# A change to a kernel

A Trainium2 kernel in raw Bass. Each change is traced through the code before it is run; then its result is given, and at the end why.

## The inputs

The reference program's inputs, by name, type and shape:

~~~text
x: float32 [16, 128, 256]
ctx_1024: float32 [16, 128, 256]
L0_xattn_wq: float32 [256, 256]
L0_xattn_bq: float32 [256]
L0_xattn_wk: float32 [256, 256]
L0_xattn_bk: float32 [256]
L0_xattn_wv: float32 [256, 256]
L0_xattn_bv: float32 [256]
L0_ffn_Wg: float32 [256, 8]
L0_ffn_bg: float32 [8]
L0_ffn_W1: float32 [8, 256, 1024]
L0_ffn_b1: float32 [8, 1024]
L0_ffn_W2: float32 [8, 1024, 256]
L0_ffn_b2: float32 [8, 256]
~~~

## The kernel

This version passes the check below. Parts that the changes do not touch are left out, as marked.

~~~python
from contextlib import ExitStack
import concourse.bass as bass
from concourse import mybir
P = 128
ALU = mybir.AluOpType
ACT = mybir.ActivationFunctionType
AX_X = mybir.AxisListType.X
F32 = mybir.dt.float32
F16 = mybir.dt.float16
BF16 = mybir.dt.bfloat16
I32 = mybir.dt.int32
def build_xattn_moe(nc, x, ctx_in, wq, bq, wk, bk, wv, bv, wg, bg, w1, b1, w2, b2, out):
    NB, S, D = x.shape
    NE, _, F = w1.shape
    HEADS = 16
    HD = D // HEADS
    DC = D // P
# ... lines 18 to 22 left out
    U = 4
    NU = NB // U
    N = NB * S
    TPE = N // P
    ITEM = 2 * P
    ROW = D + NE
    SKIP = 2 * N
    SCALE = 1.0 / HD ** 0.5
    TOPK = 2
    assert S == P and NU >= 2 and NE == 8
    x_v = x.rearrange("b s d -> s b d")
    out_v = out
    out_rows = out.rearrange("b s d -> (b s) d")
    w1_v = w1.rearrange("e (c p) f -> e p c f", p=P)
    w2_v = w2.rearrange("e (c p) d -> e p c d", p=P)
    table = nc.dram_tensor("token_table", [N, ROW], F32).ap()
    table_v = table.rearrange("(b s) d -> b s d", s=S)
    with ExitStack() as stack:
        def sb(name, shape, dt=F32):
            return stack.enter_context(nc.sbuf_tensor(name, shape, dt))
        def sem(name):
            return stack.enter_context(nc.semaphore(name))
        ident = sb("ident", [P, P])
        head_mask = sb("head_mask", [P, HC])
        earlier = sb("earlier", [P, P], BF16)
        ones_bf = sb("ones_bf", [P, P], BF16)
# ... lines 49 to 51 left out
        iota_i = sb("iota_i", [P, P], I32)
        codes_i = sb("codes_i", [P, U, NE], I32)
        tok_i = sb("tok_i", [P, NB], I32)
        tok1 = sb("tok1", [P, NB])
        minus_half = sb("minus_half", [P, NB])
        wq_sb = sb("wq_sb", [P, DC, D])
        wk_sb = sb("wk_sb", [P, DC, D])
        wv_sb = sb("wv_sb", [P, DC, D])
        wg_sb = sb("wg_sb", [P, DC, NE])
        bv_bc = sb("bv_bc", [P, D])
        bg_bc = sb("bg_bc", [P, NE])
        b2_bc = sb("b2_bc", [P, NE, D])
# ... lines 64 to 66 left out
        x_all = sb("x_all", [P, NB, D])
        ctx_sb = sb("ctx_sb", [P, D])
# ... lines 69 to 73 left out
        xn = sb("xn", [P, D])
        xcT = sb("xcT", [P, 2 * DC, P])
# ... lines 76 to 83 left out
        att = sb("att", [P, D])
        x1 = sb("x1", [P, D])
        stats2 = sb("stats2", [P, 6])
        mv2 = sb("mv2", [P, 2])
        vare2 = sb("vare2", [P, 1])
        rstd2 = sb("rstd2", [P, 1])
# ... lines 90 to 95 stand in the diff
        eq = sb("eq", [P, U, NE])
        t4 = sb("t4", [P, 4, U])
        top = sb("top", [P, TOPK, U])
        code = sb("code", [P, TOPK, U])
        onehot = sb("onehot", [P, TOPK, U, NE])
        ohw = sb("ohw", [P, TOPK, U, NE])
        wtop = sb("wtop", [P, TOPK, U])
        cw = sb("cw", [P, U, NE])
        picked = sb("picked", [P, U, NE], BF16)
        before = sb("before", [P, U, NE], BF16)
        run = sb("run", [P, NE], BF16)
        rank = sb("rank", [P, TOPK, U])
        rank_i = sb("rank_i", [P, TOPK, U], I32)
        tile_i = sb("tile_i", [P, TOPK, U], I32)
        slot_i = sb("slot_i", [P, TOPK, U], I32)
        slot_f = sb("slot_f", [P, TOPK, U])
        col_f = sb("col_f", [P, TOPK, U])
        hot_s = sb("hot_s", [P, TOPK * U, P], F16)
        hot_c = sb("hot_c", [P, TOPK * U, P], F16)
        ids = sb("ids", [P, NE * TPE])
        ids_f = sb("ids_f", [P, NE * TPE])
        ids_get = sb("ids_get", [P, NE * TPE], I32)
        ids_put = sb("ids_put", [P, NE * TPE], I32)
        cnt_f = sb("cnt_f", [P, NE])
        cnt_i = sb("cnt_i", [P, NE], I32)
        items = sb("items", [P, NE], I32)
# ... lines 122 to 127 stand in the diff
        rows1 = sb("rows1", [P, ROW])
        rows = [rows0, rows1]
        cw_next = sb("cw_next", [P, 2, NE])
        cw_now = sb("cw_now", [P, 2, NE])
        xT = sb("xT", [P, DC, ITEM])
        hT = sb("hT", [P, FC, ITEM])
        yb = sb("yb", [P, 2, D])
        yw0 = sb("yw0", [P, D])
        yw1 = sb("yw1", [P, D])
# ... lines 137 to 142 stand in the diff
        small_in = sem("bias_rows_loaded")
        bcast_in = sem("broadcast_biases_loaded")
        consts = sem("constants_built")
        pool_step = sem("pool_step")
        bias_ps = sem("biases_transposed")
# ... lines 148 to 151 left out
        xcT_ps = sem("xcT_in_psum")
        xcT_sb = sem("xcT_in_sbuf")
# ... lines 154 to 174 left out
        xn2T_sb = sem("xn2T_in_sbuf")
        lg_ps = sem("logits_in_psum")
        lg_read = sem("logits_read")
        lg_s = sem("logits_shifted")
        ex_s = sem("router_exp_done")
# ... lines 180 to 185 stand in the diff
        ids_s = sem("ids_added")
        run_s = sem("totals_done")
        cnt_ps = sem("counts_in_psum")
        lists = sem("lists_ready")
        w_in = [sem("ffn_weights0_loaded"), sem("ffn_weights1_loaded")]
# ... lines 191 to 193 left out
        xt_sb = sem("item_in_sbuf")
        h_ps = sem("hidden_in_psum")
        h_sb = sem("hidden_in_sbuf")
        y_ps = sem("y_in_psum")
        y_b = sem("y_biased")
# ... lines 199 to 205 stand in the diff
            if not isinstance(value, int):
                if eng.engine not in wait_registers:
                    wait_registers[eng.engine] = eng.alloc_register(f"wait_value_{len(wait_registers)}")
                eng.reg_mov(wait_registers[eng.engine], value)
                value = wait_registers[eng.engine]
            eng.wait_ge(consts, 1)
            eng.wait_ge(signal, value)
        def groups(eng, body):
            body(0, False)
            with eng.Fori(1, NU - 1) as q:
                body(q, False)
            body(NU - 1, True)
        @block.sync
        def _(sp):
            sp.dma_start(x_all[:, 0:U, :], x_v[:, 0:U, :]).then_inc(x_in[0], 16)
            sp.dma_start(ctx_sb[:], ctx_in[0]).then_inc(ctx_s, 16)
            sp.dma_start(x_all[:, U:, :], x_v[:, U:, :]).then_inc(x_in[1], 16)
# ... lines 223 to 228 stand in the diff
                    sp.wait_ge(x1_s, b + 1)
                    sp.dma_start(out_v[bass.ds(b, 1)].rearrange("o s d -> (o s) d"), x1[:]).then_inc(x1_out, 16)
                    sp.wait_ge(xn2_s, b + 1)
                    sp.dma_start(table_v[bass.ds(b, 1), :, 0:D].rearrange("o s d -> (o s) d"),
                                 xn2[:]).then_inc(xn2_out, 16)
                    if not (last and u >= U - 3):
# ... lines 235 to 244 stand in the diff
            sp.wait_ge(lists, 1)
            done = sp.alloc_register("sp_items_done")
            sp.reg_mov(done, 0)
            with sp.Fori(0, NE // 2 - 1) as pair:
                for par in range(2):
                    n = sp.value_load(items[0:1, bass.ds(pair * 2 + par, 1)], min_val=1, max_val=N // ITEM)
                    sp.reg_add(done, done, n)
                    sp.wait_ge(y_ps, sp.snap(done))
                    e = pair * 2 + (par + 2)
                    sp.dma_start(w1_sb[par][:], w1_v[bass.ds(e, 1)].rearrange("o p c f -> (o p) c f")
                                 ).then_inc(w_in[par], 16)
                    sp.dma_start(w2_sb[par][:], w2_v[bass.ds(e, 1)].rearrange("o p c d -> (o p) c d")
                                 ).then_inc(w_in[par], 16)
            for par in range(2):
# ... lines 259 to 267 stand in the diff
                pe.wait_ge(ctx_s, (b + 1) * 16)
                if isinstance(b, int) and b == 0:
                    pass
                else:
                    pe.wait_ge(v_sb, b)
                for j in range(2 * DC):
                    src = xn if j < DC else ctx_sb
                    m = pe.transpose(ps[:, MB, j * P:(j + 1) * P], src[:, (j % DC) * P:(j % DC + 1) * P], ident[:])
                m.then_inc(xcT_ps, 1)
                pe.wait_ge(xcT_sb, b + 1)
                if isinstance(b, int) and b == 0:
                    pe.wait_ge(wts_in, 64)
                for j in range(2 * DC):
                    w = wq_sb if j < DC else wk_sb
                    src = 0 if j < DC else DC
                    for c in range(DC):
                        m = pe.matmul(ps[:, OB, j * P:(j + 1) * P], w[:, c, (j % DC) * P:(j % DC + 1) * P],
                                      xcT[:, src + c, :], start=(c == 0), stop=(c == DC - 1))
                m.then_inc(qk_ps, 1)
                for c in range(DC):
                    m = pe.matmul(ps[:, MB, 0:D], xcT[:, DC + c, :], wv_sb[:, c, :],
                                  start=(c == 0), stop=(c == DC - 1))
                m.then_inc(v_ps, 1)
            def scores(b):
                pe.wait_ge(qk_sb, b + 1)
                for c in range(DC):
                    pe.wait_ge(kmask_s, b * DC + c + 1)
                    for g in range(HC // GH):
                        m = pe.matmul(ps[:, c * (HC // GH) + g, :], qkT[:, c, :],
                                      kmask[:, c, g * GH:(g + 1) * GH, :], start=True, stop=True)
                    m.then_inc(s_ps, 1)
            def turn_probs(b, g):
# ... lines 300 to 302 left out
                elif g == 1 and not (isinstance(b, int) and b == 0):
                    pe.wait_ge(lg_read, b)
                for i in range(GH):
                    m = pe.transpose(ps[:, PT + g % 2, i * P:(i + 1) * P], probs[:, g * GH + i, :], ident[:])
                m.then_inc(pT_ps, 1)
            def times_v(b, g, more1):
                pe.wait_ge(pT_act if g % 2 else pT_dve, b * (NG // 2) + g // 2 + 1)
                if g == 0:
                    pe.wait_ge(v_sb, b + 1)
                    if more1:
                        pe.wait_ge(qk_sb, b + 2)
                for i in range(GH):
                    m = pe.matmul(ps[i * VW:(i + 1) * VW, OB, g * P:(g + 1) * P],
# ... lines 316 to 318 left out
            def body(q, last):
                for u in range(U):
                    b = q * U + u
                    more1 = not (last and u >= U - 1)
                    more2 = not (last and u >= U - 2)
                    turn_probs(b, 0)
                    turn_probs(b, 1)
                    for g in range(NG):
                        times_v(b, g, more1)
                        if g + 2 < NG:
                            turn_probs(b, g + 2)
                    if more1:
                        scores(b + 1)
                    pe.wait_ge(o_sb, b + 1)
                    for g in range(NG):
# ... lines 334 to 339 stand in the diff
                        m = pe.transpose(ps[:, PT + 1, c * P:(c + 1) * P], xn2[:, c * P:(c + 1) * P], ident[:])
                    m.then_inc(xn2T_ps, 1)
                    pe.wait_ge(xn2T_sb, b + 1)
                    for c in range(DC):
# ... lines 344 to 360 stand in the diff
            prep(0)
# ... lines 362 to 367 stand in the diff
            pe.reg_mov(g, 1)
            chunks = pe.alloc_register("pe_chunks")
            pe.reg_mov(chunks, 0)
            def turn_item(k):
                pe.wait_ge(gat, k * 32)
                pe.wait_ge(xt_sb, k)
                for half in range(2):
                    for c in range(DC):
                        m = pe.transpose(ps[:, OB, c * ITEM + half * P:c * ITEM + (half + 1) * P],
                                         rows[half][:, c * P:(c + 1) * P], ident[:])
# ... lines 378 to 380 left out
            with pe.Fori(0, NE // 2) as pair:
                for par in range(2):
                    n = pe.value_load(items[0:1, bass.ds(pair * 2 + par, 1)], min_val=1, max_val=N // ITEM)
                    wait_alone(pe, w_in[par], pair * 32 + 32)
                    with pe.Fori(0, n) as _i:
                        k = pe.snap(g)
                        hc = pe.snap(chunks)
                        pe.wait_ge(xt_sb, k + 1)
                        for f in range(FC):
                            if f >= 4:
                                pe.wait_ge(h_sb, hc + f - 3)
                            for c in range(DC):
                                m = pe.matmul(ps[:, f % 4, 0:ITEM], w1_sb[par][:, c, f * P:(f + 1) * P],
# ... lines 394 to 400 stand in the diff
                                m = pe.matmul(ps[:, PT + half, 0:D], hT[:, f, half * P:(half + 1) * P],
                                              w2_sb[par][:, f, :], start=(f == 0), stop=(f == FC - 1))
                        m.then_inc(y_ps, 1)
                        pe.reg_add(g, g, 1)
                        pe.reg_add(chunks, chunks, FC)
        @block.scalar
        def _(act):
# ... lines 408 to 413 left out
            act.dma_start(wg_sb[:], wg.rearrange("(c p) n -> p c n", p=P)).then_inc(wts_in, 16)
            act.dma_start(bv_bc[:], bv.partition_broadcast(P)).then_inc(bcast_in, 16)
            act.dma_start(bg_bc[:], bg.partition_broadcast(P)).then_inc(bcast_in, 16)
            act.dma_start(b2_bc[:], b2.partition_broadcast(P)).then_inc(bcast_in, 16)
# ... lines 418 to 425 stand in the diff
                                           bias=negmax[:, h:h + 1])
                        if h % GH == GH - 1:
                            m.then_inc(exp_s, 1)
            def body(q, last):
                for u in range(U):
                    b = q * U + u
                    for g in (1, 3):
                        act.wait_ge(pT_ps, b * NG + g + 1)
                        if g == 3:
                            act.wait_ge(pv_s, b * NG + 2)
                        act.copy(pT[:, 1, :, :], ps[:, PT + 1, :].rearrange("p (i n) -> p i n", i=GH)
                                 ).then_inc(pT_act, 1)
# ... lines 438 to 450 stand in the diff
            with act.Fori(0, NE) as e:
                n = act.value_load(items[0:1, bass.ds(e, 1)], min_val=1, max_val=N // ITEM)
                with act.Fori(0, n) as _i:
                    k = act.snap(g)
                    for f in range(FC):
                        act.wait_ge(h_ps, k + f + 1)
                        act.activation(hT[:, f, :], ps[:, f % 4, 0:ITEM], ACT.Gelu_apprx_tanh,
                                       bias=bias_cols[:, bass.ds(e * FC + f, 1)]).then_inc(h_sb, 1)
# ... lines 459 to 465 stand in the diff
                step[0] += 1
                m.then_inc(dve_step, 1)
            def settle(own=False):
                if own:
                    wait_alone(dve, dve_step, base[0] + step[0])
                else:
                    dve.wait_ge(dve_step, base[0] + step[0])
            def ln1_stats(q):
                for u in range(U):
                    did(dve.bn_stats(stats[:, u, :],
                                     x_all[:, bass.ds(q * U + u, 1), :].rearrange("p o d -> p (o d)")))
# ... lines 477 to 480 left out
                did(dve.tensor_copy(mean[:, bass.ds(q * U, U)], mv[:, :, 0:1].rearrange("p b o -> p (b o)")))
                dve.tensor_scalar(vare[:, bass.ds(q * U, U)], mv[:, :, 1:2].rearrange("p b o -> p (b o)"),
                                  1e-5, None, ALU.add).then_inc(stats_done, 1)
            def normalise(b, q):
                dve.wait_ge(rstd_done, q + 1)
                if isinstance(b, int) and b == 0:
                    pass
                else:
                    dve.wait_ge(xcT_ps, b)
# ... lines 490 to 498 stand in the diff
                    dve.wait_ge(s_ps, b * DC)
                    dve.wait_ge(kmask_s, b * DC)
                dve.tensor_tensor(qkT[:], ps[:, OB, :].rearrange("p (j n) -> p j n", j=2 * DC),
                                  bias_cols[:, NE * FC:NBR].unsqueeze(2).to_broadcast([P, 2 * DC, P]),
                                  ALU.add).then_inc(qk_sb, 1)
            def copy_v(b):
                dve.wait_ge(v_ps, b + 1)
                if not (isinstance(b, int) and b == 0):
                    dve.wait_ge(pv_s, b * NG)
                dve.tensor_tensor(v_ext[:, :, 0:HD], ps[:, MB, 0:D].rearrange("p (h n) -> p h n", h=HEADS),
                                  bv_bc[:].rearrange("p (h n) -> p h n", h=HEADS), ALU.add).then_inc(v_sb, 1)
            def row_max(b, c):
                dve.wait_ge(s_ps, b * DC + c + 1)
                if c == 0 and not (isinstance(b, int) and b == 0):
                    dve.wait_ge(exp_s, b * NG)
                nb = HC // GH
                dve.tensor_reduce(negmax[:, c * HC:(c + 1) * HC],
                                  ps[:, c * nb:(c + 1) * nb, :].rearrange("p g (h n) -> p (g h) n", h=GH),
# ... lines 517 to 523 stand in the diff
                for u in range(U):
                    b = q * U + u
                    more1 = not (last and u >= U - 1)
                    more2 = not (last and u >= U - 2)
                    if more2:
                        normalise(b + 2, q if u < U - 2 else q + 1)
                    for g in (0, 2):
                        dve.wait_ge(pT_ps, b * NG + g + 1)
                        if g == 2:
                            dve.wait_ge(pv_s, b * NG + 1)
                        dve.tensor_copy(pT[:, 0, :, :], ps[:, PT, :].rearrange("p (i n) -> p i n", i=GH)
# ... lines 535 to 541 stand in the diff
                    settle()
                    did(dve.tensor_tensor(att[:].rearrange("p (h n) -> p h n", h=HEADS), o_v[:, :, 0:HD],
                                          inv_sum[:].unsqueeze(2).to_broadcast([P, HEADS, HD]), ALU.mult))
                    settle()
                    if not (isinstance(q, int) and q == 0 and u == 0):
                        dve.wait_ge(x1_out, b * 16)
                    dve.tensor_tensor(x1[:], att[:], x_all[:, bass.ds(b, 1), :].rearrange("p o d -> p (o d)"),
                                      ALU.add).then_inc(x1_s, 1)
                    dve.wait_ge(x1_s, b + 1)
                    did(dve.bn_stats(stats2[:], x1[:]))
                    settle(own=True)
# ... lines 553 to 578 stand in the diff
                did(dve.reciprocal(t4[:, 2, :], t4[:, 1, :]))
                settle()
                did(dve.tensor_tensor(pr[:], ex[:], bc(t4[:, 2, :]), ALU.mult))
                settle()
                src = pr
                for k in range(TOPK):
                    did(dve.tensor_reduce(top[:, k, :], src[:], AX_X, ALU.max))
                    settle()
                    did(dve.tensor_tensor(eq[:], src[:], bc(top[:, k, :]), ALU.is_equal))
                    settle()
                    did(dve.tensor_tensor(eq[:], eq[:], codes[:], ALU.mult))
                    settle()
                    did(dve.tensor_reduce(code[:, k, :], eq[:], AX_X, ALU.max))
                    settle()
                    did(dve.tensor_tensor(onehot[:, k], codes[:], bc(code[:, k, :]), ALU.is_equal))
                    settle()
                    if k == 0:
                        did(dve.scalar_tensor_tensor(pr2[:], onehot[:, 0], -2.0, pr[:], ALU.mult, ALU.add))
                        settle()
                        src = pr2
                if not (isinstance(q, int) and q == 0):
                    dve.wait_ge(rank_ps, q)
                did(dve.tensor_tensor(picked[:], onehot[:, 0], onehot[:, 1], ALU.add))
                did(dve.tensor_copy(before[:, 0, :], run[:]))
                settle()
                for u in range(1, U):
# ... lines 605 to 610 stand in the diff
                settle()
                did(dve.reciprocal(t4[:, 2, :], t4[:, 3, :]))
                settle()
                did(dve.tensor_tensor(wtop[:], top[:], t4[:, 2:3, :].to_broadcast([P, TOPK, U]), ALU.mult))
                settle()
                did(dve.tensor_tensor(ohw[:].rearrange("p k u e -> p (k u) e"),
                                      onehot[:].rearrange("p k u e -> p (k u) e"),
                                      wtop[:].rearrange("p k u -> p (k u)").unsqueeze(2).to_broadcast([P, TOPK * U, NE]),
                                      ALU.mult))
                settle()
                if not (isinstance(q, int) and q == 0):
# ... lines 622 to 632 stand in the diff
                settle()
                did(dve.tensor_scalar(tile_i[:], rank_i[:], 7, None, ALU.arith_shift_right))
                did(dve.tensor_scalar(slot_i[:], rank_i[:], P - 1, None, ALU.bitwise_and))
                settle()
                did(dve.tensor_copy(slot_f[:], slot_i[:]))
                did(dve.scalar_tensor_tensor(col_f[:], code[:], -float(TPE), tile_i[:], ALU.mult, ALU.add))
                settle()
                for k in range(TOPK):
                    for u in range(U):
                        dve.tensor_scalar(hot_s[:, k * U + u, :], iota_s[:], slot_f[:, k, u:u + 1], None, ALU.is_equal)
# ... lines 643 to 650 stand in the diff
            settle()
            did(dve.memset(v_ext[:, :, HD:HD + 1], 1.0))
            dve.wait_ge(x_in[0], 16)
            ln1_stats(0)
            dve.wait_ge(bias_ps, 1)
            did(dve.tensor_copy(bias_cols[:], ps[:, PT, 0:NBR]))
            dve.wait_ge(bcast_in, 48)
# ... lines 658 to 670 stand in the diff
            def counted(q, last):
# ... lines 672 to 679 stand in the diff
            dve.wait_ge(cnt_ps, 1)
            dve.wait_ge(run_s, 1)
            did(dve.tensor_scalar(cnt_f[:], ps[:, PT + 1, 0:NE], float(ITEM - 1), None, ALU.add))
            settle()
            did(dve.tensor_copy(cnt_i[:], cnt_f[:]))
            settle()
            did(dve.tensor_scalar(cnt_i[:], cnt_i[:], ITEM.bit_length() - 1, None, ALU.arith_shift_right))
            settle()
            did(dve.tensor_scalar(items[:], cnt_i[:], 1.0, None, ALU.max))
            did(dve.tensor_scalar(ids_get[:], ids[:], -1.0, 0.0, ALU.add, ALU.max))
            did(dve.tensor_scalar(ids_f[:], ids[:], 0.0, float(SKIP), ALU.is_equal, ALU.mult))
            settle()
            did(dve.scalar_tensor_tensor(ids_put[:], ids[:], -1.0, ids_f[:], ALU.add, ALU.add))
            settle()
            for half in range(2):
                did(dve.memset(yw[half][:], 0.0))
            settle()
            dve.memset(cw_now[:], 0.0).then_inc(lists, 1)
            g = dve.alloc_register("dve_item")
            dve.reg_mov(g, 1)
            def take_item(k):
                dve.wait_ge(xt_ps, k)
                for half in range(2):
                    dve.tensor_copy(cw_next[:, half, :], rows[half][:, D:ROW])
# ... lines 704 to 710 stand in the diff
                n = dve.value_load(items[0:1, bass.ds(e, 1)], min_val=1, max_val=N // ITEM)
# ... lines 712 to 718 stand in the diff
                    dve.wait_ge(y_ps, k)
                    for half in range(2):
                        m = dve.tensor_tensor(yb[:, half, :], ps[:, PT + half, 0:D],
# ... lines 722 to 728 stand in the diff
                    m.then_inc(y_s, 1)
                    dve.reg_add(g, g, 1)
        @block.gpsimd
        def _(pool):
            n = [0]
            def did(m):
                n[0] += 1
                m.then_inc(pool_step, 1)
            def settle():
                pool.wait_ge(pool_step, n[0])
            did(pool.memset(ident[:], 0.0))
            did(pool.memset(head_mask[:], SCALE))
            did(pool.memset(ones_bf[:], 1.0))
            did(pool.memset(minus_half[:], -0.5))
            did(pool.iota(iota_i[:], pattern=[[1, P]], base=0, channel_multiplier=0))
            did(pool.iota(codes_i[:], pattern=[[0, U], [-1, NE]], base=NE, channel_multiplier=0))
            did(pool.iota(tok_i[:], pattern=[[P, NB]], base=1, channel_multiplier=1))
            settle()
            did(pool.affine_select(out=ident[:], in_=ident[:], compare_op=ALU.not_equal, fill=1.0, base=0,
                                   pattern=[[-1, P]], channel_multiplier=1))
            did(pool.affine_select(out=earlier[:], in_=ones_bf[:], compare_op=ALU.is_gt, fill=0.0, base=0,
                                   pattern=[[1, P]], channel_multiplier=-1))
            did(pool.affine_select(out=head_mask[:], in_=head_mask[:], compare_op=ALU.is_ge, fill=0.0, base=0,
                                   pattern=[[-HD, HC]], channel_multiplier=1))
            did(pool.tensor_copy(iota_s[:], iota_i[:]))
            did(pool.tensor_copy(codes[:], codes_i[:]))
            did(pool.tensor_copy(tok1[:], tok_i[:]))
            settle()
            did(pool.tensor_scalar(iota_c[:], iota_s[:], -float(NE * TPE), None, ALU.add))
            did(pool.affine_select(out=head_mask[:], in_=head_mask[:], compare_op=ALU.is_ge, fill=0.0, base=HD - 1,
                                   pattern=[[HD, HC]], channel_multiplier=-1))
            settle()
            pool.memset(put_next[:], SKIP).then_inc(consts, 1)
            def ln1_rstd(q):
                pool.wait_ge(stats_done, q + 1)
                pool.tensor_tensor(rstd[:, bass.ds(q * U, U)], vare[:, bass.ds(q * U, U)], minus_half[:, 0:U], ALU.pow
                                   ).then_inc(rstd_done, 1)
            def mask_keys(b):
                pool.wait_ge(qk_sb, b + 1)
                for c in range(DC):
                    pool.tensor_tensor(kmask[:, c, :, :], qkT[:, DC + c:DC + c + 1, :].to_broadcast([P, HC, P]),
                                       head_mask[:].unsqueeze(2).to_broadcast([P, HC, P]), ALU.mult
                                       ).then_inc(kmask_s, 1)
            def body(q, last):
                if not last:
                    ln1_rstd(q + 1)
                for u in range(U):
                    b = q * U + u
                    pool.wait_ge(var2_s, b + 1)
                    pool.tensor_tensor(rstd2[:], vare2[:], minus_half[:, 0:1], ALU.pow).then_inc(rstd2_s, 1)
                    if not (last and u >= U - 2):
                        pool.wait_ge(s_ps, (b + 2) * DC)
                        mask_keys(b + 2)
            ln1_rstd(0)
            mask_keys(0)
            pool.wait_ge(s_ps, DC)
            mask_keys(1)
            groups(pool, body)
            pool.wait_ge(lists, 1)
# ... lines 788 to 794 stand in the diff
                for half in range(2):
# ... lines 796 to 805 stand in the diff
                                            yw[half][:], None, bounds_check=N - 1, oob_is_err=False,
                                            compute_op=ALU.add).then_inc(put_s, 16)
            with pool.Fori(0, NE) as e:
                m = pool.value_load(items[0:1, bass.ds(e, 1)], min_val=1, max_val=N // ITEM)
                with pool.Fori(0, m) as i:
                    k = pool.snap(g)
                    col = e * TPE + i * 2
                    wait_alone(pool, xt_sb, k)
# ... lines 814 to 828 stand in the diff
def kernel(**inputs):
    import numpy as _np
    import concourse.bacc as _bacc
    from concourse import mybir as _mybir
# ... lines 833 to 844 left out
~~~

## The check

Each version is built for the chip and then run in the instruction-level simulator with its race detector on. The run must end, and the outputs must be finite and agree with the reference within bounds. A version can fail by a data race, a semaphore race, a deadlock, NaN or inf, wrong values, a read of memory that it has not written, or a refusal by the build. The simulator fills memory that was never written with NaN and refuses most reads of bytes that still belong to an earlier tile.

## Change 1, to the kernel above

~~~diff
--- before.py
+++ after.py
@@ -90,6 +90,7 @@
         xn2 = sb("xn2", [P, D])
         xn2T = sb("xn2T", [P, DC, P])
         lg = sb("lg", [P, U, NE])
+        lgs = sb("lgs", [P, U, NE])
         ex = sb("ex", [P, U, NE])
         pr = sb("pr", [P, U, NE])
         pr2 = sb("pr2", [P, U, NE])
@@ -122,6 +123,7 @@
         w1_sb = [sb(f"w1_sb{i}", [P, DC, F]) for i in range(2)]
         w2_sb = [sb(f"w2_sb{i}", [P, FC, D]) for i in range(2)]
         get_idx = sb("get_idx", [P, 2], I32)
+        put_new = sb("put_new", [P, 2], I32)
         put_next = sb("put_next", [P, 2], I32)
         put_idx = sb("put_idx", [P, 2], I32)
         rows0 = sb("rows0", [P, ROW])
@@ -137,6 +139,7 @@
         yw = [yw0, yw1]
         ps = stack.enter_context(nc.psum_tensor("ps", [P, 8, 512], F32))
         PT, OB, MB = 4, 6, 7
+        RK = D
         x_in = [sem("x_in_first"), sem("x_in_rest")]
         ctx_s = sem("ctx_loaded")
         wts_in = sem("attn_weights_loaded")
@@ -180,6 +183,7 @@
         cw_s = sem("combine_weights_done")
         cw_out = sem("combine_weights_stored")
         pick_s = sem("choices_done")
+        rank_read = sem("ranks_read")
         rank_ps = sem("ranks_in_psum")
         hot_s_done = sem("onehots_done")
         ids_ps = sem("ids_in_psum")
@@ -199,7 +203,7 @@
         y_s = sem("y_scaled")
         cw_moved = sem("cw_moved")
         put_s = sem("rows_added")
-        pstep2 = sem("pool_step2")
+        put_q = sem("put_queue_moved")
         block = stack.enter_context(nc.Block())
         wait_registers = {}
         def wait_alone(eng, signal, value):
@@ -223,6 +227,10 @@
             for b in range(2):
                 sp.wait_ge(xcT_ps, b + 1)
                 sp.dma_start(ctx_sb[:], ctx_in[b + 1]).then_inc(ctx_s, 16)
+            def store_cw(q):
+                sp.wait_ge(cw_s, q + 1)
+                sp.dma_start(table_v[bass.ds(q * U, U), :, D:ROW].rearrange("b s e -> s b e"),
+                             cw[:]).then_inc(cw_out, 16)
             def body(q, last):
                 for u in range(U):
                     b = q * U + u
@@ -235,10 +243,10 @@
                         sp.wait_ge(xcT_ps, b + 3)
                         sp.dma_start(ctx_sb[:], ctx_in[bass.ds(b + 3, 1)].rearrange("o s d -> (o s) d")
                                      ).then_inc(ctx_s, 16)
-                sp.wait_ge(cw_s, q + 1)
-                sp.dma_start(table_v[bass.ds(q * U, U), :, D:ROW].rearrange("b s e -> s b e"),
-                             cw[:]).then_inc(cw_out, 16)
+                    if u == 3 and not (isinstance(q, int) and q == 0):
+                        store_cw(q - 1)
             groups(sp, body)
+            store_cw(NU - 1)
             sp.wait_ge(x1_out, NB * 16)
             sp.wait_ge(xn2_out, NB * 16)
             sp.wait_ge(cw_out, NU * 16)
@@ -259,9 +267,21 @@
                 n = sp.value_load(items[0:1, NE - 2 + par:NE - 1 + par], min_val=1, max_val=N // ITEM)
                 sp.reg_add(done, done, n)
             total = sp.snap(done)
-            wait_alone(sp, put_s, (total + 1) * 32)
+            wait_alone(sp, put_s, (total + 3) * 32)
         @block.tensor
         def _(pe):
+            def rank_group(q):
+                pe.wait_ge(pick_s, q + 1)
+                rk = ps[:, MB, RK:RK + U * NE]
+                pe.matmul(rk, earlier[:], picked[:].rearrange("p u e -> p (u e)"), start=True, stop=False)
+                pe.matmul(rk, ones_bf[:], before[:].rearrange("p u e -> p (u e)"), start=False, stop=True
+                          ).then_inc(rank_ps, 1)
+            def place_ids(q):
+                pe.wait_ge(hot_s_done, q + 1)
+                for k in range(TOPK * U):
+                    m = pe.matmul(ps[:, MB, 384:512], hot_s[:, k, :], hot_c[:, k, :],
+                                  start=(k == 0), stop=(k == TOPK * U - 1))
+                m.then_inc(ids_ps, 1)
             def prep(b):
                 pe.wait_ge(consts, 1)
                 pe.wait_ge(xn_done, b + 1)
@@ -334,6 +354,10 @@
                         m = pe.transpose(ps[:, PT, g * P:(g + 1) * P], oT_sb[:, g, :], ident[:])
                     m.then_inc(o_ps, 1)
                     if more2:
+                        if u == 2 and not (isinstance(q, int) and q == 0):
+                            pe.wait_ge(rank_read, q)
+                        if u == 3 and not (isinstance(q, int) and q == 0):
+                            pe.wait_ge(ids_s, q)
                         prep(b + 2)
                     pe.wait_ge(xn2_s, b + 1)
                     for c in range(DC):
@@ -344,17 +368,10 @@
                         m = pe.matmul(ps[:, PT + 1, D + u * NE:D + (u + 1) * NE], xn2T[:, c, :], wg_sb[:, c, :],
                                       start=(c == 0), stop=(c == DC - 1))
                     m.then_inc(lg_ps, 1)
-                pe.wait_ge(pick_s, q + 1)
-                rk = ps[:, PT + 1, 320:320 + U * NE]
-                pe.matmul(rk, earlier[:], picked[:].rearrange("p u e -> p (u e)"), start=True, stop=False)
-                pe.matmul(rk, ones_bf[:], before[:].rearrange("p u e -> p (u e)"), start=False, stop=True
-                          ).then_inc(rank_ps, 1)
-                pe.wait_ge(hot_s_done, q + 1)
-                for k in range(TOPK * U):
-                    m = pe.matmul(ps[:, PT + 1, 384:512], hot_s[:, k, :], hot_c[:, k, :],
-                                  start=(k == 0), stop=(k == TOPK * U - 1))
-                m.then_inc(ids_ps, 1)
-                wait_alone(pe, ids_s, q + 1)
+                    if u == 1 and not (isinstance(q, int) and q == 0):
+                        rank_group(q - 1)
+                    if u == 2 and not (isinstance(q, int) and q == 0):
+                        place_ids(q - 1)
             pe.wait_ge(consts, 1)
             pe.wait_ge(small_in, 48)
             pe.transpose(ps[:, PT, 0:NBR], bias_rows[:], ident[0:NBR, 0:NBR]).then_inc(bias_ps, 1)
@@ -362,6 +379,8 @@
             scores(0)
             prep(1)
             groups(pe, body)
+            rank_group(NU - 1)
+            place_ids(NU - 1)
             pe.wait_ge(run_s, 1)
             pe.matmul(ps[:, PT + 1, 0:NE], ones_bf[:], run[:], start=True, stop=True).then_inc(cnt_ps, 1)
             g = pe.alloc_register("pe_item")
@@ -394,7 +413,7 @@
                                               xT[:, c, :], start=(c == 0), stop=(c == DC - 1))
                             m.then_inc(h_ps, 1)
                         turn_item(k + 1)
-                        pe.wait_ge(y_s, k)
+                        pe.wait_ge(y_s, k + 1)
                         for f in range(FC):
                             pe.wait_ge(h_sb, hc + f + 1)
                             for half in range(2):
@@ -418,8 +437,14 @@
             for par in range(2):
                 act.dma_start(w1_sb[par][:], w1_v[par]).then_inc(w_in[par], 16)
                 act.dma_start(w2_sb[par][:], w2_v[par]).then_inc(w_in[par], 16)
-            def exp_probs(b):
-                for c in range(DC):
+            def copy_xcT(b):
+                act.wait_ge(xcT_ps, b + 1)
+                act.copy(xcT[:], ps[:, MB, :].rearrange("p (j n) -> p j n", j=2 * DC)).then_inc(xcT_sb, 1)
+            def router_exp(q):
+                act.wait_ge(lg_s, q + 1)
+                act.activation(ex[:], lgs[:], ACT.Exp).then_inc(ex_s, 1)
+            def exp_probs(b, chunks=range(DC)):
+                for c in chunks:
                     act.wait_ge(max_s, b * DC + c + 1)
                     for h in range(c * HC, (c + 1) * HC):
                         m = act.activation(probs[:, h, :], ps[:, h // GH, (h % GH) * P:(h % GH + 1) * P], ACT.Exp,
@@ -438,13 +463,20 @@
                     act.wait_ge(pv_s, (b + 1) * NG)
                     act.copy(oT_sb[:], ps[:, OB, :].rearrange("p (g n) -> p g n", g=NG)).then_inc(o_sb, 1)
                     if not (last and u >= U - 1):
-                        exp_probs(b + 1)
+                        exp_probs(b + 1, [0])
+                    if not (last and u >= U - 2):
+                        copy_xcT(b + 2)
+                    if not (last and u >= U - 1):
+                        exp_probs(b + 1, range(1, DC))
                     act.wait_ge(xn2T_ps, b + 1)
                     act.copy(xn2T[:], ps[:, PT + 1, 0:D].rearrange("p (c n) -> p c n", c=DC)).then_inc(xn2T_sb, 1)
-                act.wait_ge(lg_s, q + 1)
-                act.activation(ex[:], lg[:], ACT.Exp).then_inc(ex_s, 1)
+                    if u == 0 and not (isinstance(q, int) and q == 0):
+                        router_exp(q - 1)
+            copy_xcT(0)
             exp_probs(0)
+            copy_xcT(1)
             groups(act, body)
+            router_exp(NU - 1)
             g = act.alloc_register("act_chunks")
             act.reg_mov(g, 0)
             act.wait_ge(lists, 1)
@@ -459,7 +491,7 @@
                     act.reg_add(g, g, FC)
         @block.vector
         def _(dve):
-            PER_GROUP = 2 * U + 1 + 4 * U + 33
+            PER_GROUP = 2 * U + 1 + 4 * U + 31
             step = [0]
             base = [0]
             def did(m):
@@ -490,9 +522,6 @@
                 dve.tensor_scalar(xn[:], x_all[:, bass.ds(b, 1), :].rearrange("p o d -> p (o d)"),
                                   mean[:, bass.ds(b, 1)], rstd[:, bass.ds(b, 1)],
                                   ALU.subtract, ALU.mult).then_inc(xn_done, 1)
-            def copy_xcT(b):
-                dve.wait_ge(xcT_ps, b + 1)
-                dve.tensor_copy(xcT[:], ps[:, MB, :].rearrange("p (j n) -> p j n", j=2 * DC)).then_inc(xcT_sb, 1)
             def copy_qk(b):
                 dve.wait_ge(qk_ps, b + 1)
                 if not (isinstance(b, int) and b == 0):
@@ -517,7 +546,7 @@
                                   AX_X, ALU.max, negate=True).then_inc(max_s, 1)
             def body(q, last):
                 step[0] = 0
-                base[0] = first_steps + q * PER_GROUP
+                base[0] = first_steps + (q * PER_GROUP if isinstance(q, int) and q == 0 else q * PER_GROUP - 31)
                 if not last:
                     dve.wait_ge(x_in[1], 16)
                     ln1_stats(q + 1)
@@ -535,7 +564,8 @@
                                         ).then_inc(pT_dve, 1)
                     if more1:
                         copy_v(b + 1)
-                        row_max(b + 1, 0)
+                        for c in range(DC):
+                            row_max(b + 1, c)
                     dve.wait_ge(o_ps, b + 1)
                     o_v = ps[:, PT, :].rearrange("p (h w) -> p h w", w=VW)
                     did(dve.reciprocal(inv_sum[:], o_v[:, :, HD:HD + 1].rearrange("p h o -> p (h o)")))
@@ -553,26 +583,26 @@
                     did(dve.bn_aggr(mv2[:], stats2[:]))
                     settle()
                     dve.tensor_scalar(vare2[:], mv2[:, 1:2], 1e-5, None, ALU.add).then_inc(var2_s, 1)
-                    if more1:
-                        row_max(b + 1, 1)
                     dve.wait_ge(rstd2_s, b + 1)
                     if not (isinstance(q, int) and q == 0 and u == 0):
                         dve.wait_ge(xn2_out, b * 16)
                     dve.tensor_scalar(xn2[:], x1[:], mv2[:, 0:1], rstd2[:], ALU.subtract, ALU.mult).then_inc(xn2_s, 1)
                     if more2:
-                        copy_xcT(b + 2)
                         copy_qk(b + 2)
+                    if not (isinstance(q, int) and q == 0):
+                        [route_softmax, route_choose, route_place, route_add][u](q - 1)
                     dve.wait_ge(lg_ps, b + 1)
                     dve.tensor_tensor(lg[:, u, :], ps[:, PT + 1, D + u * NE:D + (u + 1) * NE], bg_bc[:], ALU.add
                                       ).then_inc(lg_read, 1)
-                route(q)
             def bc(ap):
                 return ap.unsqueeze(2).to_broadcast([P, U, NE])
-            def route(q):
+            def route_softmax(q):
                 dve.wait_ge(lg_read, (q + 1) * U)
                 did(dve.tensor_reduce(t4[:, 0, :], lg[:], AX_X, ALU.max))
                 settle()
-                dve.tensor_tensor(lg[:], lg[:], bc(t4[:, 0, :]), ALU.subtract).then_inc(lg_s, 1)
+                dve.tensor_tensor(lgs[:], lg[:], bc(t4[:, 0, :]), ALU.subtract).then_inc(lg_s, 1)
+                dve.wait_ge(lg_s, q + 1)
+            def route_choose(q):
                 dve.wait_ge(ex_s, q + 1)
                 did(dve.tensor_reduce(t4[:, 1, :], ex[:], AX_X, ALU.add))
                 settle()
@@ -605,6 +635,7 @@
                     did(dve.tensor_tensor(before[:, u, :], before[:, u - 1, :], picked[:, u - 1, :], ALU.add))
                     settle()
                 dve.tensor_tensor(run[:], before[:, U - 1, :], picked[:, U - 1, :], ALU.add).then_inc(pick_s, 1)
+            def route_place(q):
                 did(dve.tensor_tensor(t4[:, 3, :], top[:, 0, :], top[:, 1, :], ALU.add))
                 settle()
                 did(dve.tensor_scalar(t4[:, 3, :], t4[:, 3, :], 1e-8, None, ALU.add))
@@ -622,11 +653,12 @@
                     dve.wait_ge(cw_out, q * 16)
                 dve.tensor_tensor(cw[:], ohw[:, 0], ohw[:, 1], ALU.add).then_inc(cw_s, 1)
                 dve.wait_ge(rank_ps, q + 1)
-                rk = ps[:, PT + 1, 320:320 + U * NE].rearrange("p (u e) -> p u e", u=U)
+                rk = ps[:, MB, RK:RK + U * NE].rearrange("p (u e) -> p u e", u=U)
                 dve.wait_ge(cw_s, q + 1)
                 for k in range(TOPK):
-                    did(dve.tensor_tensor(ohw[:, k], onehot[:, k], rk, ALU.mult))
-                settle()
+                    m = dve.tensor_tensor(ohw[:, k], onehot[:, k], rk, ALU.mult)
+                m.then_inc(rank_read, 1)
+                dve.wait_ge(rank_read, q + 1)
                 did(dve.tensor_reduce(rank[:], ohw[:], AX_X, ALU.add))
                 settle()
                 did(dve.tensor_copy(rank_i[:], rank[:]))
@@ -643,8 +675,9 @@
                         m = dve.tensor_scalar(hot_c[:, k * U + u, :], iota_c[:], col_f[:, k, u:u + 1],
                                               tok1[:, bass.ds(q * U + u, 1)], ALU.is_equal, ALU.mult)
                 m.then_inc(hot_s_done, 1)
+            def route_add(q):
                 dve.wait_ge(ids_ps, q + 1)
-                dve.tensor_tensor(ids[:], ids[:], ps[:, PT + 1, 384:512], ALU.add).then_inc(ids_s, 1)
+                dve.tensor_tensor(ids[:], ids[:], ps[:, MB, 384:512], ALU.add).then_inc(ids_s, 1)
             did(dve.memset(v_ext[:], 0.0))
             did(dve.memset(ids[:], 0.0))
             did(dve.memset(run[:], 0.0))
@@ -658,13 +691,11 @@
             dve.wait_ge(consts, 1)
             settle()
             normalise(0, 0)
-            copy_xcT(0)
             copy_qk(0)
             copy_v(0)
             normalise(1, 0)
             for c in range(DC):
                 row_max(0, c)
-            copy_xcT(1)
             copy_qk(1)
             first_steps = step[0]
             counts = []
@@ -672,8 +703,9 @@
                 body(q, last)
                 counts.append(step[0])
             groups(dve, counted)
-            assert counts[0] == PER_GROUP, counts
-            step_end = base[0] + step[0]
+            assert counts[1] == PER_GROUP, counts
+            for part in (route_softmax, route_choose, route_place, route_add):
+                part(NU - 1)
             dve.wait_ge(ids_s, NU)
             dve.wait_ge(pick_s, NU)
             dve.tensor_copy(cnt_f[:], run[:]).then_inc(run_s, 1)
@@ -704,7 +736,7 @@
                 dve.tensor_copy(xT[:], ps[:, OB, :].rearrange("p (c n) -> p c n", c=DC)).then_inc(xt_sb, 1)
             dve.wait_ge(lists, 1)
             dve.memset(cw_next[:], 0.0).then_inc(xt_sb, 1)
-            dve.memset(cw_now[:], 0.0).then_inc(y_s, 1)
+            dve.memset(cw_now[:], 0.0).then_inc(y_s, 2)
             dve.wait_ge(xt_sb, 1)
             take_item(1)
             with dve.Fori(0, NE) as e:
@@ -712,7 +744,7 @@
                 with dve.Fori(0, n) as _i:
                     k = dve.snap(g)
                     dve.wait_ge(xt_sb, k + 1)
-                    dve.wait_ge(y_s, k)
+                    dve.wait_ge(y_s, k + 1)
                     dve.tensor_copy(cw_now[:], cw_next[:]).then_inc(cw_moved, 1)
                     dve.wait_ge(cw_moved, k)
                     take_item(k + 1)
@@ -722,7 +754,7 @@
                                               b2_bc[:, bass.ds(e, 1), :].rearrange("p o d -> p (o d)"), ALU.add)
                     m.then_inc(y_b, 1)
                     dve.wait_ge(y_b, k)
-                    dve.wait_ge(put_s, k * 32)
+                    dve.wait_ge(put_s, (k + 2) * 32)
                     for half in range(2):
                         m = dve.tensor_scalar(yw[half][:], yb[:, half, :],
                                               cw_now[:, half, bass.ds(e, 1)], None, ALU.mult)
@@ -788,7 +820,10 @@
             pool.wait_ge(xn2_out, NB * 16)
             pool.wait_ge(cw_out, NU * 16)
             pool.wait_ge(x1_out, NB * 16)
-            pool.memset(put_next[:], SKIP).then_inc(pstep2, 2)
+            pool.memset(put_new[:], SKIP).then_inc(put_q, 3)
+            pool.memset(put_next[:], SKIP).then_inc(put_s, 32)
+            pool.wait_ge(put_q, 3)
+            pool.wait_ge(put_s, 32)
             g = pool.alloc_register("pool_item")
             pool.reg_mov(g, 1)
             def get_rows():
@@ -796,10 +831,14 @@
                     pool.indirect_dma_start(rows[half][:], None, table,
                                             bass.IndirectOffsetOnAxis(get_idx[:, half:half + 1], 0)
                                             ).then_inc(gat, 16)
-            def put_rows(k):
-                wait_alone(pool, pstep2, k * 4 - 2)
-                pool.tensor_copy(put_idx[:], put_next[:]).then_inc(pstep2, 1)
-                wait_alone(pool, pstep2, k * 4 - 1)
+            def put_rows(k, col):
+                wait_alone(pool, put_s, k * 32)
+                wait_alone(pool, put_q, k * 3)
+                pool.tensor_copy(put_idx[:], put_next[:]).then_inc(put_q, 1)
+                wait_alone(pool, put_q, k * 3 + 1)
+                pool.tensor_copy(put_next[:], put_new[:]).then_inc(put_q, 1)
+                wait_alone(pool, put_q, k * 3 + 2)
+                pool.tensor_copy(put_new[:], ids_put[:, bass.ds(col, 2)]).then_inc(put_q, 1)
                 wait_alone(pool, y_s, k)
                 for half in range(2):
                     pool.indirect_dma_start(out_rows, bass.IndirectOffsetOnAxis(put_idx[:, half:half + 1], 0),
@@ -814,15 +853,13 @@
                     pool.tensor_copy(get_idx[:], ids_get[:, bass.ds(col, 2)]).then_inc(idx_s, 1)
                     wait_alone(pool, idx_s, k)
                     get_rows()
-                    put_rows(k)
-                    pool.tensor_copy(put_next[:], ids_put[:, bass.ds(col, 2)]).then_inc(pstep2, 3)
-                    wait_alone(pool, put_s, k * 32)
+                    put_rows(k, col)
                     pool.reg_add(g, g, 1)
             k = pool.snap(g)
             wait_alone(pool, xt_sb, k)
             get_rows()
-            put_rows(k)
-            wait_alone(pool, put_s, k * 32)
+            put_rows(k, 0)
+            put_rows(k + 1, 0)
             wait_alone(pool, gat, k * 32)
 _INS = ["x", "ctx_1024", "L0_xattn_wq", "L0_xattn_bq", "L0_xattn_wk", "L0_xattn_bk", "L0_xattn_wv", "L0_xattn_bv",
         "L0_ffn_Wg", "L0_ffn_bg", "L0_ffn_W1", "L0_ffn_b1", "L0_ffn_W2", "L0_ffn_b2"]
~~~

### Trace

1. The diff, in order.
- `lgs` and `put_new` are added as SBUF tensors. `RK = D` is new. Semaphore `rank_read` is new, and `pstep2` becomes `put_q`.
- SP: `store_cw(q - 1)` moves to u == 3 of the next group, with a last call after the groups.
- SP end wait becomes `(total + 3) * 32` on `put_s`.
- PE: `rank_group` and `place_ids` move their outputs from bank PT+1 to bank MB. Their calls move to u == 1 and u == 2 of the next group. New waits on `rank_read` and `ids_s` stand before `prep(b + 2)` at u == 2 and u == 3.
- PE FFN: `y_s` wait becomes k + 1.
- ACT: takes `copy_xcT` from DVE. `router_exp(q - 1)` runs at u == 0. `exp_probs` is split in chunks.
- DVE: `PER_GROUP` and `base` change, both `row_max` calls stand early, and `route` becomes four parts called at u = 0..3 with q - 1, after `copy_qk(b + 2)`.
- DVE FFN: the `y_s` seed is 2 and the `put_s` wait is `(k + 2) * 32`.
- Pool: put indices pass through a two-deep queue, with one more `put_rows` at the end.

2. Sizes. `ids` is [P, NE * TPE] and is added to `ps[:, MB, 384:512]`, 128 columns. With NE = 8, TPE = 16, N = 2048, NB = 16 and NU = 4. The bank is 512 columns and xcT fills `2 * DC * P` of it, viewed whole, so DC = 2 and D = 256. In MB, v uses 0:256, the ranks 256:288 and the ids 384:512, so they are disjoint.

3. Does `start=True` of the rank matmuls hurt v in MB? The Trainium skill's page "PSUM — Partial Sum Buffer" says that the first-matmul flag clears bits over the bank and not data. The v group of `prep(b + 2)` is finished in PE order before `rank_group`, so v's data stays.

4. Can DVE's `copy_v` read MB while PE writes ranks or ids? For q = 1, u = 1, b = 5, `prep(7)` writes v(7) and `rank_group(0)` follows. `copy_v(7)` waits `pv_s` >= 7 * NG, reached only by `times_v` of item 6, later on PE. Matmuls complete in program order per the tensor page, so the read comes after. `place_ids(0)` after item 6 is guarded likewise by item 7's `pv_s`, which `copy_v(8)` needs.

5. ACT's `copy_xcT`. At item b it waits `xcT_ps` >= b + 3. The prior readers of `xcT` are matmuls of `prep(b + 1)`, earlier on PE than these transposes. PE waits `xcT_sb` before its next matmuls and before v overwrites MB. Startup is copy 0, `exp_probs(0)`, copy 1. Scores(0) precedes `prep(1)` on PE, so the order has no cycle.

6. Early `row_max(b + 1, 1)`. It waits `s_ps` of chunk 1. The c = 0 call has waited `exp_s` >= (b + 1) * NG, so `negmax` is no longer read by ACT. The scores are issued on PE before `o_ps`, so DVE reaches them before its `o_ps` wait.

7. The `dve_step` count. Softmax gives 1. Choose gives 3, then 5 * 2 + 1 = 11, then 2, then 3, in all 19. Place gives 5 before `cw`, then `rank`, `rank_i`, `tile_i`, `slot_i`, `slot_f`, `col_f`, 6. The sum is 1 + 19 + 11 = 31. Group 0 has `PER_GROUP - 31` steps, and `base` for q >= 1 subtracts exactly 31. The counts agree.

8. Router data. `lg` of group q - 1 is complete before `route_softmax(q - 1)`, which runs before `lg[:, 0, :]` is rewritten in group q. `lgs` is written before ACT reads it through `lg_s`. ACT's `router_exp(0)` comes at item 4, and DVE asks for `ex_s` at item 5. At item 5, PE increments `lg_ps` before `rank_group(0)` waits `pick_s` >= 1, and DVE reaches `route_choose(0)` once `copy_qk(7)` is served by `prep(7)`, which has no new wait at u == 1. This trip passes.

9. Item 6 (q = 1, u = 2) on PE. Here `last` is false because NU = 4, so `more2` is true. PE executes `pe.wait_ge(rank_read, q)`, that is >= 1, and only then `prep(8)`. Who raises `rank_read`? Only `m.then_inc(rank_read, 1)` in `route_place`. Group 0 never calls it, as the calls are under `not (isinstance(q, int) and q == 0)`. The first call is `route_place(0)` on DVE at u == 2 of q = 1, the same item.

10. What precedes that call on DVE? The lines are `if more2: copy_qk(b + 2)` and then `[route_softmax, route_choose, route_place, route_add][u](q - 1)`. `copy_qk(8)` begins with `dve.wait_ge(qk_ps, b + 1)`, so it needs `qk_ps` >= 9. `qk_ps` is raised once per `prep`. Before item 6's prep, preps 0 to 7 have run and the count is 8. The ninth increment is inside `prep(8)`.

11. Could either side get past? PE is one in-order stream and stands at `rank_read` >= 1 with `prep(8)` behind it. DVE stands at `qk_ps` >= 9 with `route_place(0)` behind it. No other engine increments either semaphore. ACT waits in `copy_xcT(8)` for the ninth `xcT_ps`, also inside `prep(8)`. The cycle closes whatever the timing.

12. The same shape at u == 3: PE waits `ids_s` >= 1 before `prep(9)`, and DVE's `route_add(0)` stands behind `copy_qk(9)`, which needs `prep(9)`. It is a second cycle, never reached.

13. FFN queue. Seed 32 on `put_s` makes the first `put_rows(1)` pass. DVE's `(k + 2) * 32` at k = 1 needs 96, from the seed plus puts 1 and 2; put 2 needs `y_s` >= 2, given by the seed. The end total (items + 2 puts plus the seed) matches `(total + 3) * 32`. This part balances.

14. Weighing. Groups 0 and items 4 and 5 show no race or bad value in the printed lines. At item 6 a certain wait cycle between PE and DVE stops the kernel. The forecast is a deadlock.

Verdict before the run: it deadlocks (chance of passing: 2 in 100).

### Result

The version deadlocked.

~~~text
DeadlockException: Deadlock detected!
simulate(): machine quiescent with 9 timeline(s) still parked — deadlock:
  Core 0: DVE waits for PE, PE waits for DVE.
  The program has branches, so an instruction said to be still to come may never run.
  Core 0: DVE is stuck at I-2808 (RegisterAlu, just before kernel.py:530): qk_in_psum (Sem115) is 8 and must be >= 9. PE I-788 (Matmult, kernel.py:304) adds 1 on each pass of its loop, and PE is stuck in that loop at I-976; 5 more instructions would add to it.
  Core 0: PE is stuck at I-976 (EventSemaphore, just after kernel.py:354): ranks_read (Sem144) is 0 and must be >= 1. DVE I-2839 (TensorTensor, kernel.py:659) would add 1, but comes 17 instructions after I-2808, where DVE is stuck; 2 more instructions would add to it.
  Core 0: ACT is stuck at I-1937 (TensorCopy, kernel.py:442): xcT_in_psum (Sem113) is 8 and must be >= 9. PE I-779 (Matmult, kernel.py:295) adds 1 on each pass of its loop, and PE is stuck in that loop at I-976; 5 more instructions would add to it.
  Core 0: PL is stuck at I-3499 (TensorTensor, kernel.py:801): qk_in_sbuf (Sem116) is 8 and must be >= 9. DVE I-2572 (TensorTensor, kernel.py:530) adds 1 on each pass of its loop, and DVE is stuck in that loop at I-2808; 5 more instru
~~~

## Trying a fix

Steps 9 to 11 found this. PE's `rank_read` wait (0, needs 1) stands before `prep(8)`; DVE's `copy_qk(8)` wait (`qk_in_psum` 8, needs 9) stands before `route_place(0)`. ACT and Pool hang behind them. Step 12's `ids_s` cycle is the same slip and needs the same reordering.

~~~diff
--- before.py
+++ after.py
@@ -588,8 +588,8 @@
                         dve.wait_ge(xn2_out, b * 16)
                     dve.tensor_scalar(xn2[:], x1[:], mv2[:, 0:1], rstd2[:], ALU.subtract, ALU.mult).then_inc(xn2_s, 1)
+                    if not (isinstance(q, int) and q == 0):
+                        [route_softmax, route_choose, route_place, route_add][u](q - 1)
                     if more2:
                         copy_qk(b + 2)
-                    if not (isinstance(q, int) and q == 0):
-                        [route_softmax, route_choose, route_place, route_add][u](q - 1)
                     dve.wait_ge(lg_ps, b + 1)
                     dve.tensor_tensor(lg[:, u, :], ps[:, PT + 1, D + u * NE:D + (u + 1) * NE], bg_bc[:], ALU.add
~~~

`route_place(0)` needs only `rank_group(0)` from item 5, and `route_add(0)` only `place_ids(0)` from item 6, so each can release PE before the corresponding prep. The waits protecting MB stay. `copy_qk` adds no `dve_step`, so the count of 31 holds. `router_exp` and `pick_s` still come in time. The main risk is later code that the deadlock hid, above all the put queue and its 32 seeded on the DMA semaphore `put_s`; its printed counts balance. Chance of passing: 81 in 100.

The patched version stopped with an error in the simulator.

~~~text
RuntimeError: Attempt to update semaphore #164 rows_added in software dma but it must start at 0 and instead its value is 32
~~~

### A second try, on top of the first

The first fault is gone: the run stops at a second one that it hid. `rows_added` (`put_s`) must start at 0 for its first software DMA, and holds 32. `pool.memset(put_next[:], SKIP).then_inc(put_s, 32)`, set by the change, put it there so that `put_rows(1)` passes its `k * 32` wait. Step 13 balanced the counts but not who raises them. The Trainium skill's page "DMA: Bandwidth & Descriptors" asks for a dedicated semaphore, 0 at first DMA use. A repair must keep the waits `k * 32`, `(k + 2) * 32` and `(total + 3) * 32` satisfied by DMAs alone. A pair of scatters whose indices are all `SKIP` supplies that 32 and stores nothing. Lowering every count would leave a wait for 0. No other printed DMA semaphore is seeded by compute.

~~~diff
--- before.py
+++ after.py
@@ -821,7 +821,12 @@
             pool.wait_ge(cw_out, NU * 16)
             pool.wait_ge(x1_out, NB * 16)
-            pool.memset(put_new[:], SKIP).then_inc(put_q, 3)
-            pool.memset(put_next[:], SKIP).then_inc(put_s, 32)
-            pool.wait_ge(put_q, 3)
+            pool.memset(put_new[:], SKIP).then_inc(put_q, 1)
+            pool.memset(put_next[:], SKIP).then_inc(put_q, 1)
+            pool.memset(put_idx[:], SKIP).then_inc(put_q, 1)
+            wait_alone(pool, put_q, 3)
+            for half in range(2):
+                pool.indirect_dma_start(out_rows, bass.IndirectOffsetOnAxis(put_idx[:, half:half + 1], 0),
+                                        yw[half][:], None, bounds_check=N - 1, oob_is_err=False,
+                                        compute_op=ALU.add).then_inc(put_s, 16)
             pool.wait_ge(put_s, 32)
             g = pool.alloc_register("pool_item")
~~~

`put_s` now starts at 0 and reaches 32 through two DMAs before `put_rows(1)`, so every later count stands. `put_q` still reaches 3. The extra pair reads `yw`, zeroed before `lists`, and DVE rewrites `yw` only at `put_s` 96; `put_idx` is rewritten only after 32. `SKIP` lies outside the bounds, as in the first two queued puts. What remains is a race in the FFN queue or its end that neither run has reached. Chance of passing: 85 in 100.

The patched version passed the check.

The run confirms both repairs together: the kernel ends with right outputs and no reported race, though the patched version was not run on a chip. The reordering cures the wait cycle but orders more than it needs: `copy_qk(b + 2)` now follows the router part at u == 0 and u == 1 too, and all of `route_place`, where the rank read alone frees MB. The dummy scatters add DMA work, and the second try was wrong that a repair must keep the counts. With the seed dropped, every `put_s` count could be 32 lower, since a wait for at least 0 passes at once. The first hunk ran alone in the first try, where the seed stopped it; the second was not tested alone.

## Why change 1 failed

Two rules decide the case. Each engine meets its waits in program order, so two engines hang when each increment lies behind the other's wait. Before the change, ranks and ids went to bank PT+1, and PE asked for `pick_s`, `hot_s_done` and `ids_s` only at the group's end, after all that group's preps. The next group's preps came after those waits, but `route` needed none of them: DVE's last `copy_qk` before it was served by a prep that PE had already issued. The Trainium skill's debugging page lists unsatisfiable semaphore waits as a cause of hangs, so a chip would hang too.

The second fault rests on the DMA page's rule that a DMA's semaphore must be 0 at its first DMA use. Before the change the memset raised `pstep2`, and only scatters raised `put_s`. The dummy pair restores that: its indices lie outside `bounds_check=N - 1` and `oob_is_err=False` lets them pass. It supplies the count by real completions, so the check is met and not merely silenced.

The trace in hindsight. The forecast of a deadlock was right, and steps 9 to 11 decided it. The recount of step 7 gives 1 + 19 + 11 = 31.

Step 12 named a second cycle on `ids_s`. No run stopped at it. The patched version does not have it, since `route_add` now precedes `copy_qk(b + 2)`.

Step 13 balanced the counts of `put_s` but did not weigh its seed, and the first try's forecast leaned on the same balance. The run of that try showed the fault. In the patched version the queue keeps its counts, and the check found no race past item 6 or in the FFN part.

To carry over. When a wait for a deferred reader is placed before a producer step, check on the reader's engine that no earlier call waits for that same producer step. Test it at the first loop trip where the new wait applies. When a count is seeded, check also who raises it: a semaphore that software DMAs raise has to be 0 at the first of them.
